# A change to a kernel

A Trainium2 kernel in raw Bass. Each change is traced through the code before it is run; then its result is given, and at the end why.

## The kernel

This version passes the check below. Parts that the changes do not touch are left out, as marked.

~~~python
import concourse.bass as bass
from concourse import mybir
from contextlib import ExitStack
def xattn_moe_kernel(nc, x, ctx, mask, Ws, W, w, b, Wcw, bcw, Wcb, bcb, gate_w, gate_b, w1, b1, w2, b2, out):
    fp32 = mybir.dt.float32
    i32 = mybir.dt.int32
    u32 = mybir.dt.uint32
    f32r = mybir.dt.float32r
    ALU = mybir.AluOpType
    ACT = mybir.ActivationFunctionType
    X = mybir.AxisListType.X
    ds = bass.ds
    P = 128
    B, S, D = x.shape
    T = ctx.shape[1]
    E, _, FF = w1.shape
    DC = D // P
    NI = S // P
    NF = FF // P
    TOK = B * S
    CAP = -(-5 * TOK // (4 * E))
    NS = CAP // P
    assert NS * P == CAP and NF % 8 == 0 and B % 2 == 0
    G = 4
    NG = -(-T // G)
    TP = NG * G
    HB_ = B // 2
    EPS = 1e-5
    NEG = 1e30
    BIG = 1.0e6
    MAGIC = 1597463007.0
    PAY = D + 4
    QF = 2
    NU = NF // QF
    NW = 4
    assert NU % 2 == 0 and NS == NW + 1 and NU >= 4
    buf = nc.dram_tensor("dispatched", (E * CAP, PAY), fp32, kind="Internal").ap()
    out_rows = out.rearrange("b s d -> (b s) d")
    st = ExitStack()
    with st:
        def sb(name, shape, dt=fp32):
            return st.enter_context(nc.sbuf_tensor(name, shape, dt))
        def sem(name):
            return st.enter_context(nc.semaphore(name))
        def phase():
            return st.enter_context(ExitStack())
        def part(stack, name, shape, dt=fp32):
            return stack.enter_context(nc.sbuf_tensor(name, shape, dt))[(slice(None),) * len(shape)]
        b1T = sb("b1T", [P, E * NF])
        tiles_ctl = sb("tiles_ctl", [1, E], i32)
        slot_idx = [sb(f"slot_idx{k}", [P, NI], u32) for k in (0, 1)]
        ident = sb("ident", [P, P])
# ... lines 53 to 93 left out
        lgd = sb("lgd", [P, NI, E])
        lraw = [sb(f"lraw{k}", [P, 3, NI, E]) for k in (0, 1)]
        counts_in = sb("counts_in", [P, 3, NI, E])
        lge = sb("lge", [P, NI, E])
# ... lines 98 to 103 left out
        pos = sb("pos", [P, 5, NI])
        out_idx = sb("out_idx", [P, NS], u32)
        load_n = sb("load_n", [1, 3, E])
        tile_edge = sb("tile_edge", [1, E, NS - 1])
        past_tile = sb("past_tile", [1, E, NS - 1])
        attention = phase()
        prelude = phase()
        Ws_sb = part(prelude, "Ws_sb", [P, DC, D])
        ctx_sb = part(prelude, "ctx_sb", [T, B, D])
        perm = part(prelude, "perm", [T, B, T])
        wc_wide = part(prelude, "wc_wide", [P, 2, DC, P])
        ctxT = part(prelude, "ctxT", [P, DC, B, T])
        maskw = part(prelude, "maskw", [T, B, P])
        b1rows = part(prelude, "b1rows", [E * NF, P])
        gw_rows = part(prelude, "gw_rows", [E, D])
        W_sb = part(prelude, "W_sb", [P, DC, D])
        blank = part(prelude, "blank", [P, PAY])
        prelude.close()
        h_ring = part(attention, "h_ring", [P, G, DC, S])
        partial = part(attention, "partial", [P, 2, S])
        rho_rows = part(attention, "rho_rows", [G, S])
        logit_rows = part(attention, "logit_rows", [E, S])
        z = part(attention, "z", [P, NI, T])
        pw = part(attention, "pw", [P, 2, NI, T])
        pay = [part(attention, f"pay{k}", [P, NI, PAY]) for k in (0, 1)]
        W_high = part(attention, "W_high", [P, DC, D], f32r)
        W_low = part(attention, "W_low", [P, DC, D], f32r)
        xn = part(attention, "xn", [P, NI, D])
        xnT_high = part(attention, "xnT_high", [P, DC, S], f32r)
        xnT_low = part(attention, "xnT_low", [P, DC, S], f32r)
        featT = [part(attention, f"featT{k}", [P, DC, S]) for k in (0, 1)]
        txtT = part(attention, "txtT", [P, DC, B, TP])
        bias_row = part(attention, "bias_row", [P, B, T])
        cw_row = part(attention, "cw_row", [P, B, T])
        cb_row = part(attention, "cb_row", [P, B, T])
        x_all = part(attention, "x_all", [P, B, NI, D])
        attention.close()
        experts = phase()
        w1s = [part(experts, f"w1s{k}", [P, DC, QF * P]) for k in (0, 1)]
        w2s = [part(experts, f"w2s{k}", [P, QF, D]) for k in (0, 1)]
        xin = part(experts, "xin", [P, 2, NS, PAY])
        hx = [part(experts, f"hx{k}", [P, D]) for k in (0, 1)]
        y_out = part(experts, "y_out", [P, NS, D])
        b2wide = part(experts, "b2wide", [P, 2, D])
        relu_out = part(experts, "relu_out", [P, QF, CAP])
        xh = part(experts, "xh", [P, 2, DC, CAP], f32r)
        xl = part(experts, "xl", [P, 2, DC, CAP], f32r)
        w1h = [part(experts, f"w1h{k}", [P, DC, QF * P], f32r) for k in (0, 1)]
        w1l = [part(experts, f"w1l{k}", [P, DC, QF * P], f32r) for k in (0, 1)]
        w2h = [part(experts, f"w2h{k}", [P, QF, D], f32r) for k in (0, 1)]
        w2l = [part(experts, f"w2l{k}", [P, QF, D], f32r) for k in (0, 1)]
        hh = [part(experts, f"hh{k}", [P, QF, CAP], f32r) for k in (0, 1)]
        hl = [part(experts, f"hl{k}", [P, QF, CAP], f32r) for k in (0, 1)]
        PS = st.enter_context(nc.psum_tensor("PS", [P, 8, 512], fp32))
        bankA = [PS[:, q, :] for q in (0, 1, 6, 7)]
        bankP = [PS[:, 2, :], PS[:, 3, :]]
        bankR = PS[0:G, 2:4, :]
        bankT = PS[:, 4, :]
        bankL = PS[:, 5, :]
        bankY = PS[:, 0:NS, :]
        bankH = [PS[:, 5, :], PS[:, 6, :]]
        bankH4 = PS[:, 7, :]
        s_const = sem("const_built")
        s_mask = sem("mask_loaded")
        s_ctx = sem("keys_loaded")
        s_Ws = sem("key_projection_loaded")
        s_ldw = sem("small_weights_loaded")
        s_ldW = sem("W_loaded")
        s_x = [sem(f"x_loaded_{n}") for n in range(B)]
        s_blank = sem("slots_blanked")
        s_pre = sem("prelude_dve_step")
        s_preA = sem("prelude_bank_filled")
        s_preF = sem("prelude_bank_read")
        s_preA2 = sem("attended_keys_counted")
        s_perm = sem("permutations_built")
        s_gw = sem("gate_weights_transposed")
        s_gwr = sem("gate_weights_in_sbuf")
        s_wide = sem("wide_columns_built")
        s_ctl = sem("group_counts_ready")
        s_ln = sem("ln_chain")
        s_xn = sem("xn_ready")
        s_xnhigh = sem("xnT_high_parts_ready")
        s_Wsplit = sem("W_split")
        s_clear = sem("psum_cleared")
        s_afull = sem("bankA_filled")
        s_afree = sem("bankA_read")
        s_h = sem("tanh_ready")
# ... lines 191 to 203 left out
        s_lraw = sem("raw_logits_ready")
        s_lread = sem("bankL_read")
# ... lines 206 to 208 left out
        s_lnx = sem("x_statistics_ready")
# ... lines 210 to 241 left out
        s_yo = sem("expert_rows_written")
        rawL = bankL[:, 0:NI * E].rearrange("p (i e) -> p i e", i=NI)
        cntL = bankL[:, NI * E:3 * NI * E].rearrange("p (q i e) -> p q i e", q=2, i=NI)
        def z_half(rows, hf):
            return rows[:, hf * HB_:(hf + 1) * HB_, :].rearrange("p b t -> p (b t)")
        WIDE = NW * P
        HP = QF + 1
        FILLS = [s for p in range(NU // 2 - 1) for s in (p, p + 2)]
        assert sorted(set(FILLS)) == list(range(NS))
        PRE_FILLS = B + 2 + 4 + 2 * DC + 1
        EPI_STEPS = 31
        RUN_STEPS = 14
        def wait_apart(engine, semaphore, value):
            value = value if isinstance(value, int) else engine.to_reg(value)
            engine.wait_ge(s_const, 1)
            engine.wait_ge(semaphore, value)
        block = st.enter_context(nc.Block())
        @block.sync
        def _(sp):
            def load_x(n):
                sp.dma_start(x_all[:, n, :, :], x[n].rearrange("(i p) d -> p i d", p=P)).then_inc(s_x[n], 16)
# ... lines 263 to 265 left out
            sp.dma_start(ctx_sb, ctx.rearrange("b t d -> t b d")).then_inc(s_ctx, 16)
            sp.dma_start(W_sb[:, :, :], W.rearrange("(c p) e -> p c e", p=P)).then_inc(s_ldW, 16)
            sp.dma_start(Ws_sb, Ws.rearrange("(c p) e -> p c e", p=P)).then_inc(s_Ws, 16)
            for n in range(1, B):
                load_x(n)
            def load_w1(e, i, k):
                sp.dma_start(w1s[k][:, :, :], w1[ds(e, 1), :, ds(i * QF * P, QF * P)]
                             .rearrange("e (c p) f -> p (e c) f", p=P)).then_inc(s_w1[k], 16)
            def load_w2(e, i, k):
                sp.dma_start(w2s[k][:, :, :], w2[ds(e, 1), ds(i * QF * P, QF * P), :]
                             .rearrange("e (g p) d -> p (e g) d", p=P)).then_inc(s_w2[k], 16)
            def batch(bb, k):
                sp.wait_ge(s_x2, bb + 1)
                sp.dma_start(out[bb].rearrange("(i p) d -> p i d", p=P), pay[k][:, :, 0:D]).then_inc(s_store[k], 16)
# ... lines 280 to 286 left out
            def load_rows(e):
                sp.dma_start(xin[:, ds(e % 2, 1), :, :].rearrange("p k s d -> p (k s) d"),
                             buf[ds(e * CAP, CAP), :].rearrange("(s p) d -> p s d", p=P)).then_inc(s_xin, 16)
                sp.dma_start(b2wide[:, ds(e % 2, 1), :].rearrange("p k d -> p (k d)"),
                             b2[ds(e, 1), :].broadcast_to([P, D])).then_inc(s_b2, 16)
# ... lines 292 to 294 left out
            for k in (0, 1):
                sp.wait_ge(s_store[k], HB_ * 16 + 16)
            load_rows(0)
            def expert(e, last):
                def ahead(j, i, k, e_to, i_to, rows=False):
                    sp.wait_ge(s_w1l, j + 1)
                    load_w1(e_to, i_to, k)
                    if rows:
                        sp.wait_ge(s_yr, e * NS + 1)
                        load_rows(e + 1)
                    sp.wait_ge(s_w2l, j + 1)
                    load_w2(e_to, i_to, k)
# ... lines 307 to 317 left out
            for k in (0, 1):
                sp.wait_ge(s_store[k], HB_ * 16 + 16)
            sp.wait_ge(s_yo, E * NS * 16)
            sp.wait_ge(s_blank, 16)
        @block.gpsimd
        def _(pool):
            pool.memset(ones[:, :], 1.0).then_inc(s_const, 1)
            pool.memset(ident[:, :], 0.0).then_inc(s_const, 1)
            pool.memset(blank[:, :], 0.0).then_inc(s_const, 1)
            pool.memset(onesel[:, :, :], 0.0).then_inc(s_const, 1)
# ... lines 328 to 354 left out
            pool.wait_ge(s_const, 17)
            pool.wait_ge(s_ldw, 9 * 16)
            pool.wait_ge(s_x[B - 1], 16)
            pool.dma_start(buf.rearrange("(s p) d -> p s d", p=P),
# ... lines 359 to 361 left out
            def batch(bb, k):
                wait_apart(pool, s_lread, bb + 3)
                step = 0
                def link(ins):
                    nonlocal step
                    step += 1
                    ins.then_inc(s_run, 1)
                    wait_apart(pool, s_run, bb * RUN_STEPS + step)
# ... lines 370 to 400 left out
            for k in (0, 1):
                pool.wait_ge(s_store[k], HB_ * 16 + 16)
            with pool.Fori(0, E) as e:
                for s in range(NS):
# ... lines 405 to 411 left out
        def _(act):
            act.dma_start(gw_rows[:, :], gate_w).then_inc(s_ldw, 16)
            act.dma_start(b1rows[:, :], b1.rearrange("e (f p) -> (e f) p", p=P)).then_inc(s_ldw, 16)
            act.dma_start(w_col[:, :], w.rearrange("(c p) o -> p (c o)", p=P),
                          allow_slow_non_contiguous=True).then_inc(s_ldw, 16)
            act.dma_start(b_col[:, :], b.rearrange("o (c p) -> p (o c)", p=P),
                          allow_slow_non_contiguous=True).then_inc(s_ldw, 16)
            act.dma_start(wc_col[:, 0, :], Wcw.rearrange("o (c p) -> p (o c)", p=P),
                          allow_slow_non_contiguous=True).then_inc(s_ldw, 16)
            act.dma_start(wc_col[:, 1, :], Wcb.rearrange("o (c p) -> p (o c)", p=P),
                          allow_slow_non_contiguous=True).then_inc(s_ldw, 16)
            act.dma_start(bc_col[:, 0:1], bcw.rearrange("(a o) -> a o", a=1).broadcast_to([P, 1])).then_inc(s_ldw, 16)
            act.dma_start(bc_col[:, 1:2], bcb.rearrange("(a o) -> a o", a=1).broadcast_to([P, 1])).then_inc(s_ldw, 16)
            act.dma_start(gb_row[:, :], gate_b.rearrange("(a o) -> a o", a=1).broadcast_to([P, E])).then_inc(s_ldw, 16)
            act.wait_ge(s_ldW, 16)
            act.activation(W_high[:, :, :], W_sb[:, :, :], ACT.Copy).then_inc(s_Wsplit, 1)
            def x_highs(n):
                for c in range(DC):
                    wait_apart(act, s_afull, n * 2 * DC + c + 1)
                    act.activation(xnT_high[:, c, :], bankA[c], ACT.Copy).then_inc(s_xnhigh, 1)
            def column(tensor, n, i):
                return tensor[:, ds(n, 1), i:i + 1].rearrange("p b i -> p (b i)")
            def normalise(n):
                wait_apart(act, s_afull, n * 2 * DC - DC)
                for i in range(NI):
                    ins = act.activation(xn[:, i, :], x_all[:, ds(n, 1), i, :].rearrange("p b d -> p (b d)"),
                                         ACT.Identity, bias=column(shift_x, n, i),
                                         scale=column(rstd_x.bitcast(fp32), n, i))
                ins.then_inc(s_xn, 1)
            x_highs(0)
            f = 0
            def filled():
                nonlocal f
                f += 1
                act.wait_ge(s_preA, f)
                return bankP[(f - 1) % 2]
            for n in range(B):
                bk = filled()
                act.activation(ctxT[:, :, n, :], bk[:, 0:DC * T].rearrange("p (c t) -> p c t", c=DC),
                               ACT.Copy).then_inc(s_preF, 1)
            for hf in (0, 1):
                bk = filled()
                act.activation(z_half(bias_row, hf), bk[:, 0:HB_ * T], ACT.Copy).then_inc(s_preF, 1)
            for which in (cw_row, cb_row):
                for hf in (0, 1):
                    bk = filled()
                    act.activation(z_half(which, hf), bk[:, 0:HB_ * T], ACT.Copy).then_inc(s_preF, 1)
            act.wait_ge(s_ldw, 9 * 16)
            for c in range(DC):
                for hf in (0, 1):
                    bk = filled()
                    act.activation(txtT[:, c, hf * HB_:(hf + 1) * HB_, 0:T],
                                   bk[:, 0:HB_ * T].rearrange("p (b t) -> p b t", b=HB_),
                                   ACT.Identity, bias=b_col[:, c:c + 1]).then_inc(s_preF, 1)
            bk = filled()
            act.activation(b1T[:, :], bk[:, 0:E * NF], ACT.Copy).then_inc(s_preF, 1)
            assert f == PRE_FILLS
            act.wait_ge(s_preF, PRE_FILLS)
            x_highs(1)
            act.wait_ge(s_lnx, 2)
            act.wait_ge(s_ctl, 1)
            def gate_exp(bb):
                act.wait_ge(s_lgd, bb + 1)
                act.activation(lge[:, :, :], lgd[:, :, :], ACT.Exp).then_inc(s_lge, 1)
            def batch(bb, k, last):
                n = act.value_load(ctl[0:1, 0, ds(bb, 1)], min_val=1, max_val=NG)
                k0 = act.value_load(ctl[0:1, 1, ds(bb, 1)], min_val=0, max_val=B * NG)
                if not last:
                    normalise(bb + 2)
                wait_apart(act, s_afree, 2 * DC * (bb + 1))
                with act.Fori(0, n) as g:
# ... lines 483 to 488 left out
                if not last:
                    x_highs(bb + 2)
                act.wait_ge(s_zs, bb + 1)
                act.activation(z[:, :, :], z[:, :, :], ACT.Exp).then_inc(s_exp, 1)
                gate_exp(bb)
                act.wait_ge(s_wsin, bb + 1)
                for m in (0, 1):
                    act.activation(ws[:, m, :], ws_in[:, m, :], ACT.Tanh, bias=bc_col[:, m:m + 1]).then_inc(s_ws, 1)
            with act.Fori(0, HB_ - 1) as i:
                for k in (0, 1):
                    batch(2 * i + k, k, False)
# ... lines 500 to 503 left out
            def w1_high(j, k, n):
                act.wait_ge(s_w1[k], (n + 1) * 16)
                act.wait_ge(s_up, HP * j + HP)
                act.activation(w1h[k][:, :, :], w1s[k][:, :, :], ACT.Copy).then_inc(s_w1h, 1)
            def w2_high(j, k, n):
                act.wait_ge(s_w2[k], (n + 1) * 16)
                act.wait_ge(s_dn, j + 1)
                act.activation(w2h[k][:, :, :], w2s[k][:, :, :], ACT.Copy).then_inc(s_w2h, 1)
            def hidden(j):
                for m in range(HP):
                    act.wait_ge(s_hl, HP * j + m + 1)
                    wait_apart(act, s_up, HP * (j + 2) + m + 1)
                    for f in ([m] if m < QF else range(QF)):
                        src, cols = (bankH[f], slice(0, WIDE)) if m < QF else                             (bankH4[:, f * P:(f + 1) * P], slice(WIDE, CAP))
                        ins = act.activation(relu_out[:, f, cols], src, ACT.Relu, bias=b1T[:, ds(j * QF + f, 1)])
                    ins.then_inc(s_hf, 1)
            def x_high(fill, e, s, bank):
                act.wait_ge(s_xf, fill + 1)
                act.activation(xh[:, ds(e % 2, 1), :, ds(s * P, P)].rearrange("p k c n -> p (k c) n"),
                               bankH[bank].rearrange("p (c n) -> p c n", c=DC), ACT.Copy).then_inc(s_xh, 1)
            w1_high(0, 0, 0)
            for n, s in enumerate(FILLS):
                x_high(n, 0, s, n % 2)
            def first_turn(e):
                w1_high(e * NU + 1, 1, e * (NU // 2))
                hidden(e * NU)
                w2_high(e * NU, 0, e * (NU // 2))
# ... lines 531 to 568 left out
        def _(dve):
            def wait(engine, semaphore, value):
                engine.wait_ge(semaphore, value)
            class Chain:
                def __init__(self, semaphore, base):
                    self.semaphore, self.base, self.n = semaphore, base, 0
                def link(self, ins, apart=False):
                    self.n += 1
                    ins.then_inc(self.semaphore, 1)
                    (wait_apart if apart else wait)(dve, self.semaphore, self.base + self.n)
            dve.sem_inc(s_rfree, 1)
            dve.sem_inc(s_hfree, G)
# ... lines 581 to 616 left out
            def rsqrt(chain, y_bits, var, n):
                v, t0, t1 = rsq_v[:, n, :], rsq_t[:, 0, n, :], rsq_t[:, 1, n, :]
                y = y_bits.bitcast(fp32)
                chain.link(dve.tensor_scalar(v, var, EPS, None, ALU.add))
                chain.link(dve.tensor_scalar(y_bits, v.bitcast(i32), -0.5, MAGIC, ALU.mult, ALU.add))
                for _ in range(3):
                    chain.link(dve.tensor_tensor(t0, y, y, ALU.mult))
                    chain.link(dve.scalar_tensor_tensor(t1, t0, -0.5, v, ALU.mult, ALU.mult))
                    chain.link(dve.scalar_tensor_tensor(y, t1, 1.5, y, ALU.add, ALU.mult))
                return y, v
            def moments(chain, batches):
                for n in batches:
                    dve.wait_ge(s_x[n], 16)
                    for i in range(NI):
                        ins = dve.bn_stats(ln_st[:, n, i, :], x_all[:, n, i, :])
                chain.link(ins)
                for n in batches:
                    for i in range(NI):
                        ins = dve.bn_aggr(ln_mv[:, n, i, :], ln_st[:, n, i, :])
                chain.link(ins)
                some = slice(batches[0], batches[-1] + 1)
                dve.tensor_copy(mean_x[:, some, :], ln_mv[:, some, :, 0])
                chain.link(dve.tensor_copy(var_x[:, some, :], ln_mv[:, some, :, 1]))
                y, v = rsqrt(chain, rstd_x[:, some, :], var_x[:, some, :], some)
                dve.scalar_tensor_tensor(shift_x[:, some, :], mean_x[:, some, :], -1.0, y, ALU.mult, ALU.mult)
                chain.link(dve.tensor_tensor(std_x[:, some, :], v, y, ALU.mult))
                dve.sem_inc(s_lnx, 1)
            def one(tensor, n):
                return tensor[:, ds(n, 1), :].rearrange("p b i -> p (b i)")
            def normalise(n):
                for i in range(NI):
                    ins = dve.tensor_scalar(xn[:, i, :], x_all[:, ds(n, 1), i, :].rearrange("p b d -> p (b d)"),
                                            one(mean_x, n)[:, i:i + 1], one(rstd_x.bitcast(fp32), n)[:, i:i + 1],
                                            ALU.subtract, ALU.mult)
                ins.then_inc(s_xn, 1)
            def x_lows(n):
                for c in range(DC):
                    wait_apart(dve, s_xnhigh, n * DC + c + 1)
                    dve.tensor_tensor(xnT_low[:, c, :], bankA[c], xnT_high[:, c, :].bitcast(fp32), ALU.subtract)\
                       .then_inc(s_afree, 1)
            def logit_evac(n):
                wait_apart(dve, s_lprod, n + 1)
                dve.tensor_copy(logit_rows[:, :], bankL[0:E, :]).then_inc(s_lrows, 1)
            def evac_f(n, k, c):
                wait_apart(dve, s_afull, n * 2 * DC + DC + c + 1)
                dve.tensor_copy(featT[k][:, c, :], bankA[c]).then_inc(s_afree, 1)
            moments(pre, [0])
            normalise(0)
            dve.wait_ge(s_Wsplit, 1)
            dve.tensor_tensor(W_low[:, :, :], W_sb[:, :, :], W_high[:, :, :].bitcast(fp32), ALU.subtract)\
               .then_inc(s_Wsplit, 1)
            x_lows(0)
            dve.wait_ge(s_ldw, 9 * 16)
            for m in (0, 1):
                for c in range(DC):
                    dve.tensor_scalar(wc_wide[:, m, c, :], ones[:, :], wc_col[:, m, c:c + 1], None, ALU.mult)
            dve.tensor_scalar(wsel[:, :, :], onesel[:, :, :], w_col[:, 0:1], None, ALU.mult).then_inc(s_wide, 1)
            for c in range(DC):
                evac_f(0, 0, c)
            dve.wait_ge(s_gw, 1)
            gate_psum = bankP[1][:, 0:DC * E].rearrange("p (c e) -> p c e", c=DC)
            pre.link(dve.tensor_copy(gwT_high[:, :, :], gate_psum))
            dve.tensor_tensor(gwT_low[:, :, :], gate_psum, gwT_high[:, :, :].bitcast(fp32), ALU.subtract)\
               .then_inc(s_gwr, 1)
            logit_evac(0)
            moments(pre, list(range(1, B)))
            dve.wait_ge(s_lraw, 1)
            dve.tensor_copy(lraw[0][:, 0, :, :], rawL).then_inc(s_lread, 1)
            normalise(1)
            dve.wait_ge(s_preF, B + 2)
            pre.link(dve.tensor_scalar(bias_row[:, :, :], bias_row[:, :, :], -1.0, NEG, ALU.add, ALU.mult))
            dve.wait_ge(s_preF, B + 6)
            x_lows(1)
            logit_evac(1)
            dve.wait_ge(s_lraw, 2)
            dve.tensor_copy(lraw[1][:, 0, :, :], rawL).then_inc(s_lread, 1)
            def groups(bb, k, next_features):
                n = dve.value_load(ctl[0:1, 0, ds(bb, 1)], min_val=1, max_val=NG)
                k0 = dve.value_load(ctl[0:1, 1, ds(bb, 1)], min_val=0, max_val=B * NG)
                if next_features:
                    for c in range(DC):
                        evac_f(bb + 1, 1 - k, c)
                with dve.Fori(0, n) as g:
                    kk = k0 + g
                    for t in range(G):
                        dve.wait_ge(s_h, kk * G + t + 1)
                        dve.wait_ge(s_hfree, kk * G + t + 3)
                        chain = Chain(s_gch, kk * 2 * G + 2 * t)
                        part = partial[:, t % 2, :]
                        chain.link(dve.tensor_scalar(part, h_ring[:, t, 1, :], w_col[:, 1:2], None, ALU.mult))
                        chain.link(dve.scalar_tensor_tensor(part, h_ring[:, t, 2, :], w_col[:, 2:3], part,
                                                            ALU.mult, ALU.add))
                        dve.scalar_tensor_tensor(part, h_ring[:, t, 3, :], w_col[:, 3:4], part,
                                                 ALU.mult, ALU.add).then_inc(s_sum, 1)
                        if t == 0:
                            rows(kk + bb, kk)
                rows(k0 + n + bb, k0 + n)
                dve.wait_ge(s_row, k0 + n + bb + 2)
            def rows(copy, kk):
                dve.wait_ge(s_hfree, kk * G + G)
                dve.wait_ge(s_row, copy + 1)
                dve.tensor_copy(rho_rows[:, :], bankR[:, ds((kk + 1) % 2, 1), :].rearrange("p a f -> p (a f)"))\
                   .then_inc(s_rfree, 1)
            def gates_of_experts(bb, k):
                dve.wait_ge(s_lge, bb + 1)
                dve.tensor_reduce(psum_e[:, :], lge[:, :, :], X, ALU.add).then_inc(s_gsum, 1)
                wait_apart(dve, s_gsum, bb + 1)
                dve.reciprocal(pay[k][:, :, D + 2], psum_e[:, :]).then_inc(s_slot, 1)
            def epilogue(bb, ib, k, last):
                ep = Chain(s_ep, bb * EPI_STEPS)
                rT = bankT.rearrange("p (i t) -> p i t", i=NI)[:, :, G:G + T]
                def key_row(r):
                    return r[:, ds(bb, 1), :].broadcast_to([P, NI, T])
# ... lines 730 to 785 left out
                if not last:
                    dve.wait_ge(s_lraw, bb + 3)
                    dve.tensor_copy(lraw[k][:, 0, :, :], rawL)
                dve.tensor_copy(counts_in[:, 1:3, :, :], cntL).then_inc(s_lread, 1)
                assert ep.n == EPI_STEPS, ep.n
            dve.sem_inc(s_row, 1)
# ... lines 792 to 806 left out
            fin.link(dve.tensor_reduce(load_n[:, 1, :], past_tile[:, :, :], X, ALU.add))
            dve.tensor_scalar(tiles_ctl[:, :], load_n[:, 1, :], 1.0, None, ALU.add).then_inc(s_tiles, 1)
            dve.memset(PS[:, :, :], 0.0).then_inc(s_clear, 1)
            def rows_of(e):
                return xin[:, ds(e % 2, 1), :, :].rearrange("p k s d -> p (k s) d")
            def w1_low(j, k):
                dve.wait_ge(s_w1h, j + 1)
                dve.tensor_tensor(w1l[k][:, :, :], w1s[k][:, :, :], w1h[k][:, :, :].bitcast(fp32), ALU.subtract)\
                   .then_inc(s_w1l, 1)
            def w2_low(j, k):
                dve.wait_ge(s_w2h, j + 1)
                dve.tensor_tensor(w2l[k][:, :, :], w2s[k][:, :, :], w2h[k][:, :, :].bitcast(fp32), ALU.subtract)\
                   .then_inc(s_w2l, 1)
            def hidden(j, k):
                for m in range(HP):
                    part_of = (slice(None), m, slice(0, WIDE)) if m < QF else (slice(None), slice(None), slice(WIDE, CAP))
                    src, high, low = relu_out[part_of], hh[k][part_of], hl[k][part_of]
                    dve.wait_ge(s_dn, j + 1)
                    dve.wait_ge(s_hf, HP * (j + 1) + m + 1)
                    dve.tensor_copy(high, src).then_inc(s_hh, 1)
                    dve.wait_ge(s_hh, HP * j + m + 1)
                    dve.tensor_tensor(low, src, high.bitcast(fp32), ALU.subtract).then_inc(s_hl, 1)
            def x_rows(fill, e, s, b):
                dve.wait_ge(s_xin, (e + 1) * 16)
                if fill is not None:
                    dve.wait_ge(s_xf, fill - 1)
                rows = rows_of(e)
                tile = lambda a, z: rows[:, ds(s, 1), a:z].rearrange("p s d -> p (s d)")
                dve.tensor_scalar(hx[b][:, :], tile(0, D), tile(D, D + 1), tile(D + 1, D + 2),
                                  ALU.subtract, ALU.mult).then_inc(s_hx, 1)
            def x_low(fill, e, s, bank):
                dve.wait_ge(s_xh, fill + 1)
                cols = [q[:, ds(e % 2, 1), :, ds(s * P, P)].rearrange("p k c n -> p (k c) n") for q in (xh, xl)]
                dve.tensor_tensor(cols[1], bankH[bank].rearrange("p (c n) -> p c n", c=DC), cols[0].bitcast(fp32),
                                  ALU.subtract).then_inc(s_xl, 1)
            def residual(e):
                dve.wait_ge(s_b2, (e + 1) * 16)
                dve.wait_ge(s_yfree, e + 1)
                rows = rows_of(e)
                b2e = b2wide[:, ds(e % 2, 1), :].rearrange("p k d -> p (k d)")
                for s in range(NS):
                    dve.scalar_tensor_tensor(y_out[:, s, :], b2e, rows[:, s, D + 2:D + 3], rows[:, s, 0:D],
                                             ALU.mult, ALU.add)
                dve.tensor_copy(out_idx[:, :], rows[:, :, D + 3]).then_inc(s_u, 1)
            def finish(e):
                rows = rows_of(e)
                dve.wait_ge(s_u, e + 1)
                dve.wait_ge(s_dn, (e + 1) * NU + 2)
                for s in range(NS):
                    dve.scalar_tensor_tensor(y_out[:, s, :], bankY[:, s, :], rows[:, s, D + 2:D + 3], y_out[:, s, :],
                                             ALU.mult, ALU.add).then_inc(s_yr, 1)
            def first_turn(e):
                w1_low(e * NU + 1, 1)
                hidden(e * NU, 0)
                w2_low(e * NU, 0)
# ... lines 862 to 898 left out
        def _(pe):
# ... lines 900 to 903 left out
            def transposed(n):
                pe.wait_ge(s_xn, n + 1)
                for c in range(DC):
                    if not (isinstance(n, int) and n == 0):
                        wait_apart(pe, s_afree, n * 2 * DC - DC + c + 1)
                    for i in range(NI):
                        ins = pe.transpose(bankA[c][:, i * P:(i + 1) * P], xn[:, i, c * P:(c + 1) * P], ident[:, :])
                    ins.then_inc(s_afull, 1)
            def logit_products(n):
                if not (isinstance(n, int) and n == 0):
                    pe.wait_ge(s_lread, n)
                wait_apart(pe, s_xnhigh, n * DC + DC)
                for m, (gt, xt) in enumerate(((gwT_high, xnT_high), (gwT_low, xnT_high), (gwT_high, xnT_low))):
                    if m == 2:
                        wait_apart(pe, s_afree, n * 2 * DC + DC)
                    for c in range(DC):
                        ins = pe.matmul(bankL[0:E, :], gt[:, c, :], xt[:, c, :],
                                        start=(m == 0 and c == 0), stop=(m == 2 and c == DC - 1))
                ins.then_inc(s_lprod, 1)
            def raw_logits(n):
                wait_apart(pe, s_lrows, n + 1)
                for i in range(NI):
                    ins = pe.matmul(bankL[:, i * E:(i + 1) * E], logit_rows[:, i * P:(i + 1) * P],
                                    ident[0:E, 0:E], start=True, stop=True)
                ins.then_inc(s_lraw, 1)
            def project(n, chunks):
                wait_apart(pe, s_afree, n * 2 * DC + DC)
                for c2 in chunks:
                    for m, (wt, xt) in enumerate(((W_high, xnT_high), (W_low, xnT_high), (W_high, xnT_low))):
                        for c in range(DC):
                            ins = pe.matmul(bankA[c2], wt[:, c, c2 * P:(c2 + 1) * P], xt[:, c, :],
                                            start=(m == 0 and c == 0), stop=(m == 2 and c == DC - 1))
                    ins.then_inc(s_afull, 1)
            transposed(0)
            pe.wait_ge(s_Wsplit, 2)
            project(0, range(DC))
            pe.wait_ge(s_ldw, 9 * 16)
            for c in range(DC):
                ins = pe.transpose(bankP[1][:, c * E:(c + 1) * E], gw_rows[:, c * P:(c + 1) * P], ident[0:E, 0:E])
            ins.then_inc(s_gw, 1)
            pe.wait_ge(s_gwr, 1)
            logit_products(0)
            raw_logits(0)
            pe.wait_ge(s_ctx, 16)
            pe.wait_ge(s_perm, 1)
            f = 0
            def bank():
                nonlocal f
                f += 1
                if f > 2:
                    pe.wait_ge(s_preF, f - 2)
                return bankP[(f - 1) % 2]
            for n in range(B):
                bk = bank()
                for c in range(DC):
                    ins = pe.matmul(bk[:, c * T:(c + 1) * T], ctx_sb[:, n, c * P:(c + 1) * P], perm[:, n, :],
                                    start=True, stop=True)
                ins.then_inc(s_preA, 1)
            for hf in (0, 1):
                bk = bank()
                for n in range(HB_):
                    ins = pe.matmul(bk[:, n * T:(n + 1) * T], maskw[:, hf * HB_ + n, :], perm[:, hf * HB_ + n, :],
                                    start=True, stop=True)
                ins.then_inc(s_preA, 1)
            def keys(c, hf):
                return ctxT[:, c, hf * HB_:(hf + 1) * HB_, :].rearrange("p b t -> p (b t)")
            pe.wait_ge(s_wide, 1)
            pe.wait_ge(s_preF, B)
            for m in (0, 1):
                for hf in (0, 1):
                    bk = bank()
                    for c in range(DC):
                        ins = pe.matmul(bk[:, 0:HB_ * T], wc_wide[:, m, c, :], keys(c, hf),
                                        start=(c == 0), stop=(c == DC - 1))
                    ins.then_inc(s_preA, 1)
            pe.wait_ge(s_Ws, 16)
            for c2 in range(DC):
                for hf in (0, 1):
                    bk = bank()
                    for c in range(DC):
                        ins = pe.matmul(bk[:, 0:HB_ * T], Ws_sb[:, c, c2 * P:(c2 + 1) * P], keys(c, hf),
                                        start=(c == 0), stop=(c == DC - 1))
                    ins.then_inc(s_preA, 1)
            bk = bank()
            pe.transpose(bk[:, 0:E * NF], b1rows[:, :], ident[:, :]).then_inc(s_preA, 1)
            assert f == PRE_FILLS
            pe.wait_ge(s_preF, PRE_FILLS)
            transposed(1)
            logit_products(1)
            project(1, range(DC - 1))
            raw_logits(1)
            pe.wait_ge(s_ctl, 1)
            def tokens_first(copy, g):
                wait_apart(pe, s_rfree, copy + 2)
                for i in range(NI):
                    ins = pe.matmul(bankT[:, ds(g * G + i * P, G)], rho_rows[:, i * P:(i + 1) * P],
                                    ident[0:G, 0:G], start=True, stop=True)
                ins.then_inc(s_row, 1)
            def batch(bb, k, last, next_features=True):
                n = pe.value_load(ctl[0:1, 0, ds(bb, 1)], min_val=1, max_val=NG)
                k0 = pe.value_load(ctl[0:1, 1, ds(bb, 1)], min_val=0, max_val=B * NG)
                if next_features:
                    project(bb + 1, [DC - 1])
                with pe.Fori(0, n) as g:
                    kk = k0 + g
                    pe.wait_ge(s_rfree, kk + bb + 1)
                    bk = bankR[:, ds(kk % 2, 1), :].rearrange("p a f -> p (a f)")
                    for t in range(G):
                        wait_apart(pe, s_h, kk * G + t + 1)
                        pe.matmul(bk, wsel[:, t, :], h_ring[:, t, 0, :], start=(t == 0), stop=False)
                        wait_apart(pe, s_sum, kk * G + t + 1)
                        pe.matmul(bk, onesel[:, t, :], partial[:, t % 2, :], start=False,
                                  stop=(t == G - 1)).then_inc(s_hfree, 1)
                        if t == 0:
# ... lines 1018 to 1024 left out
                pe.wait_ge(s_oh, bb + 1)
                pe.wait_ge(s_lread, bb + 2)
                oh = onehot[:, :, :].rearrange("p i e -> p (i e)")
                pe.matmul(bankL[:, NI * E:2 * NI * E], triu[:, :], oh, start=True, stop=True)
# ... lines 1029 to 1036 left out
            def by_tiles(n, emit):
                with pe.If(n < NW):
                    emit(NW - 1)
                with pe.Else():
                    with pe.If(n < NS):
                        emit(NW)
                    with pe.Else():
                        emit(NS)
            def fill(n, b, j=None):
                pe.wait_ge(s_hx, n + 1)
                if j is None:
                    if n > 1:
                        pe.wait_ge(s_xl, n - 1)
                else:
                    pe.wait_ge(s_hf, HP * (j + 1) + b + 1)
                for c in range(DC):
                    ins = pe.transpose(bankH[b][:, c * P:(c + 1) * P], hx[b][:, c * P:(c + 1) * P], ident[:, :])
                ins.then_inc(s_xf, 1)
            def up(e, j, k, n, fills):
                pe.wait_ge(s_w1l, j + 1)
                pe.wait_ge(s_xl, fills)
                pe.wait_ge(s_hf, HP * (j + 1))
                def product(dst, f, a, z):
                    for c in range(DC):
                        for m, (wt, xt) in enumerate(((w1h, xh), (w1h, xl), (w1l, xh))):
                            ins = pe.matmul(dst, wt[k][:, c, f * P:(f + 1) * P],
                                            xt[:, ds(e % 2, 1), c, a:z].rearrange("p k n -> p (k n)"),
                                            start=(c == 0 and m == 0), stop=(c == DC - 1 and m == 2))
                    return ins
                def emit(tiles):
                    wide = min(tiles, NW) * P
                    for f in range(QF):
                        product(bankH[f][:, 0:wide], f, 0, wide).then_inc(s_up, 1)
                    if tiles > NW:
                        for f in range(QF):
                            ins = product(bankH4[:, f * P:(f + 1) * P], f, WIDE, CAP)
                        ins.then_inc(s_up, 1)
                    else:
                        pe.matmul(bankH4[:, 0:P], w1h[k][:, 0, 0:P],
                                  xh[:, ds(e % 2, 1), 0, WIDE:CAP].rearrange("p k n -> p (k n)"),
                                  start=True, stop=True).then_inc(s_up, 1)
                by_tiles(n, emit)
            def down(j, k, n, first=False, between=None):
                pe.wait_ge(s_w2l, j + 1)
                pe.wait_ge(s_hl, HP * (j + 2))
                def emit(tiles):
                    for f in range(QF):
                        if f == QF - 1 and between is not None:
                            between()
                        for s in range(tiles):
                            for m, (ht, wt) in enumerate(((hh, w2h), (hh, w2l), (hl, w2h))):
                                ins = pe.matmul(bankY[:, s, :], ht[k][:, f, s * P:(s + 1) * P], wt[k][:, f, :],
                                                start=(first and f == 0 and m == 0), stop=True,
                                                skip_group_check=True)
                    ins.then_inc(s_dn, 1)
# ... lines 1092 to 1098 left out
                def pair(j, b):
                    up(e, j, 0, n, b)
                    if not last:
                        fill(b, 0, j)
                    down(j - 1, 1, n, between=None if last else lambda: fill(b + 1, 1, j))
                    up(e, j + 1, 1, n, base if last else b + 2)
                    down(j, 0, n)
# ... lines 1106 to 1118 left out
_INS = ['x', 'ctx_1024', 'mask_BxS2_ik0', 'L0_xattn_Ws', 'L0_xattn_W', 'L0_xattn_w', 'L0_xattn_b', 'L0_xattn_Wcw',
        'L0_xattn_bcw', 'L0_xattn_Wcb', 'L0_xattn_bcb', 'L0_ffn_gate_w', 'L0_ffn_gate_b', 'L0_ffn_w1', 'L0_ffn_b1',
        'L0_ffn_w2', 'L0_ffn_b2']
def kernel(**inputs):
# ... lines 1123 to 1128 left out
    for name in _INS:
        a = _np.ascontiguousarray(inputs[name])
        arrays[f"in_{name}_dram"] = a
        args.append(nc.dram_tensor(f"in_{name}_dram", a.shape, _mybir.dt.from_np(a.dtype), kind="ExternalInput").ap())
    shape = inputs['x'].shape
    out = nc.dram_tensor("out_0_dram", shape, _mybir.dt.float32, kind="ExternalOutput").ap()
# ... lines 1135 to 1138 left out
~~~

## The check

Each version is built for the chip and then run in the instruction-level simulator with its race detector on. The run must end, and the outputs must be finite and agree with the reference within bounds. A version can fail by a data race, a semaphore race, a deadlock, NaN or inf, wrong values, a read of memory that it has not written, or a refusal by the build. The simulator fills memory that was never written with NaN and refuses most reads of bytes that still belong to an earlier tile.

## Change 1, to the kernel above

~~~diff
--- before.py
+++ after.py
@@ -110,22 +110,22 @@
         prelude = phase()
         Ws_sb = part(prelude, "Ws_sb", [P, DC, D])
         ctx_sb = part(prelude, "ctx_sb", [T, B, D])
+        W_sb = part(prelude, "W_sb", [P, DC, D])
         perm = part(prelude, "perm", [T, B, T])
         wc_wide = part(prelude, "wc_wide", [P, 2, DC, P])
         ctxT = part(prelude, "ctxT", [P, DC, B, T])
         maskw = part(prelude, "maskw", [T, B, P])
         b1rows = part(prelude, "b1rows", [E * NF, P])
         gw_rows = part(prelude, "gw_rows", [E, D])
-        W_sb = part(prelude, "W_sb", [P, DC, D])
         blank = part(prelude, "blank", [P, PAY])
         prelude.close()
         h_ring = part(attention, "h_ring", [P, G, DC, S])
         partial = part(attention, "partial", [P, 2, S])
         rho_rows = part(attention, "rho_rows", [G, S])
-        logit_rows = part(attention, "logit_rows", [E, S])
         z = part(attention, "z", [P, NI, T])
         pw = part(attention, "pw", [P, 2, NI, T])
         pay = [part(attention, f"pay{k}", [P, NI, PAY]) for k in (0, 1)]
+        logit_rows = part(attention, "logit_rows", [E, S])
         W_high = part(attention, "W_high", [P, DC, D], f32r)
         W_low = part(attention, "W_low", [P, DC, D], f32r)
         xn = part(attention, "xn", [P, NI, D])
@@ -174,6 +174,7 @@
         s_pre = sem("prelude_dve_step")
         s_preA = sem("prelude_bank_filled")
         s_preF = sem("prelude_bank_read")
+        s_lateF = sem("gates_and_b1_read")
         s_preA2 = sem("attended_keys_counted")
         s_perm = sem("permutations_built")
         s_gw = sem("gate_weights_transposed")
@@ -248,7 +249,7 @@
         HP = QF + 1
         FILLS = [s for p in range(NU // 2 - 1) for s in (p, p + 2)]
         assert sorted(set(FILLS)) == list(range(NS))
-        PRE_FILLS = B + 2 + 4 + 2 * DC + 1
+        PRE_FILLS = B + 2 + 2 * DC
         EPI_STEPS = 31
         RUN_STEPS = 14
         def wait_apart(engine, semaphore, value):
@@ -423,8 +424,6 @@
             act.dma_start(bc_col[:, 0:1], bcw.rearrange("(a o) -> a o", a=1).broadcast_to([P, 1])).then_inc(s_ldw, 16)
             act.dma_start(bc_col[:, 1:2], bcb.rearrange("(a o) -> a o", a=1).broadcast_to([P, 1])).then_inc(s_ldw, 16)
             act.dma_start(gb_row[:, :], gate_b.rearrange("(a o) -> a o", a=1).broadcast_to([P, E])).then_inc(s_ldw, 16)
-            act.wait_ge(s_ldW, 16)
-            act.activation(W_high[:, :, :], W_sb[:, :, :], ACT.Copy).then_inc(s_Wsplit, 1)
             def x_highs(n):
                 for c in range(DC):
                     wait_apart(act, s_afull, n * 2 * DC + c + 1)
@@ -438,7 +437,6 @@
                                          ACT.Identity, bias=column(shift_x, n, i),
                                          scale=column(rstd_x.bitcast(fp32), n, i))
                 ins.then_inc(s_xn, 1)
-            x_highs(0)
             f = 0
             def filled():
                 nonlocal f
@@ -452,10 +450,8 @@
             for hf in (0, 1):
                 bk = filled()
                 act.activation(z_half(bias_row, hf), bk[:, 0:HB_ * T], ACT.Copy).then_inc(s_preF, 1)
-            for which in (cw_row, cb_row):
-                for hf in (0, 1):
-                    bk = filled()
-                    act.activation(z_half(which, hf), bk[:, 0:HB_ * T], ACT.Copy).then_inc(s_preF, 1)
+            act.wait_ge(s_ldW, 16)
+            act.activation(W_high[:, :, :], W_sb[:, :, :], ACT.Copy).then_inc(s_Wsplit, 1)
             act.wait_ge(s_ldw, 9 * 16)
             for c in range(DC):
                 for hf in (0, 1):
@@ -463,12 +459,12 @@
                     act.activation(txtT[:, c, hf * HB_:(hf + 1) * HB_, 0:T],
                                    bk[:, 0:HB_ * T].rearrange("p (b t) -> p b t", b=HB_),
                                    ACT.Identity, bias=b_col[:, c:c + 1]).then_inc(s_preF, 1)
-            bk = filled()
-            act.activation(b1T[:, :], bk[:, 0:E * NF], ACT.Copy).then_inc(s_preF, 1)
             assert f == PRE_FILLS
             act.wait_ge(s_preF, PRE_FILLS)
+            x_highs(0)
+            act.wait_ge(s_Wsplit, 2)
             x_highs(1)
-            act.wait_ge(s_lnx, 2)
+            act.wait_ge(s_lnx, 3)
             act.wait_ge(s_ctl, 1)
             def gate_exp(bb):
                 act.wait_ge(s_lgd, bb + 1)
@@ -514,7 +510,7 @@
                     act.wait_ge(s_hl, HP * j + m + 1)
                     wait_apart(act, s_up, HP * (j + 2) + m + 1)
                     for f in ([m] if m < QF else range(QF)):
-                        src, cols = (bankH[f], slice(0, WIDE)) if m < QF else                             (bankH4[:, f * P:(f + 1) * P], slice(WIDE, CAP))
+                        src, cols = (bankH[f], slice(0, WIDE)) if m < QF else                             (bankH4[:, (2 * f + 1) * P:(2 * f + 2) * P], slice(WIDE, CAP))
                         ins = act.activation(relu_out[:, f, cols], src, ACT.Relu, bias=b1T[:, ds(j * QF + f, 1)])
                     ins.then_inc(s_hf, 1)
             def x_high(fill, e, s, bank):
@@ -660,17 +656,26 @@
             def evac_f(n, k, c):
                 wait_apart(dve, s_afull, n * 2 * DC + DC + c + 1)
                 dve.tensor_copy(featT[k][:, c, :], bankA[c]).then_inc(s_afree, 1)
+            def read_raw(n):
+                dve.wait_ge(s_lraw, n + 1)
+                dve.tensor_copy(lraw[n][:, 0, :, :], rawL).then_inc(s_lread, 1)
             moments(pre, [0])
             normalise(0)
+            moments(pre, [1])
             dve.wait_ge(s_Wsplit, 1)
             dve.tensor_tensor(W_low[:, :, :], W_sb[:, :, :], W_high[:, :, :].bitcast(fp32), ALU.subtract)\
                .then_inc(s_Wsplit, 1)
-            x_lows(0)
             dve.wait_ge(s_ldw, 9 * 16)
             for m in (0, 1):
                 for c in range(DC):
                     dve.tensor_scalar(wc_wide[:, m, c, :], ones[:, :], wc_col[:, m, c:c + 1], None, ALU.mult)
             dve.tensor_scalar(wsel[:, :, :], onesel[:, :, :], w_col[:, 0:1], None, ALU.mult).then_inc(s_wide, 1)
+            moments(pre, list(range(2, B)))
+            x_lows(0)
+            dve.wait_ge(s_afull, DC)
+            normalise(1)
+            dve.wait_ge(s_preF, B + 2)
+            pre.link(dve.tensor_scalar(bias_row[:, :, :], bias_row[:, :, :], -1.0, NEG, ALU.add, ALU.mult))
             for c in range(DC):
                 evac_f(0, 0, c)
             dve.wait_ge(s_gw, 1)
@@ -679,17 +684,18 @@
             dve.tensor_tensor(gwT_low[:, :, :], gate_psum, gwT_high[:, :, :].bitcast(fp32), ALU.subtract)\
                .then_inc(s_gwr, 1)
             logit_evac(0)
-            moments(pre, list(range(1, B)))
-            dve.wait_ge(s_lraw, 1)
-            dve.tensor_copy(lraw[0][:, 0, :, :], rawL).then_inc(s_lread, 1)
-            normalise(1)
-            dve.wait_ge(s_preF, B + 2)
-            pre.link(dve.tensor_scalar(bias_row[:, :, :], bias_row[:, :, :], -1.0, NEG, ALU.add, ALU.mult))
-            dve.wait_ge(s_preF, B + 6)
+            read_raw(0)
             x_lows(1)
             logit_evac(1)
-            dve.wait_ge(s_lraw, 2)
-            dve.tensor_copy(lraw[1][:, 0, :, :], rawL).then_inc(s_lread, 1)
+            read_raw(1)
+            late = 0
+            for which in (cw_row, cb_row):
+                for hf in (0, 1):
+                    late += 1
+                    dve.wait_ge(s_preA, PRE_FILLS + late)
+                    dve.tensor_copy(z_half(which, hf), bankP[late % 2][:, 0:HB_ * T]).then_inc(s_lateF, 1)
+            dve.wait_ge(s_preA, PRE_FILLS + late + 1)
+            dve.tensor_copy(b1T[:, :], bankP[(late + 1) % 2][:, 0:E * NF]).then_inc(s_lateF, 1)
             def groups(bb, k, next_features):
                 n = dve.value_load(ctl[0:1, 0, ds(bb, 1)], min_val=1, max_val=NG)
                 k0 = dve.value_load(ctl[0:1, 1, ds(bb, 1)], min_val=0, max_val=B * NG)
@@ -934,16 +940,6 @@
                             ins = pe.matmul(bankA[c2], wt[:, c, c2 * P:(c2 + 1) * P], xt[:, c, :],
                                             start=(m == 0 and c == 0), stop=(m == 2 and c == DC - 1))
                     ins.then_inc(s_afull, 1)
-            transposed(0)
-            pe.wait_ge(s_Wsplit, 2)
-            project(0, range(DC))
-            pe.wait_ge(s_ldw, 9 * 16)
-            for c in range(DC):
-                ins = pe.transpose(bankP[1][:, c * E:(c + 1) * E], gw_rows[:, c * P:(c + 1) * P], ident[0:E, 0:E])
-            ins.then_inc(s_gw, 1)
-            pe.wait_ge(s_gwr, 1)
-            logit_products(0)
-            raw_logits(0)
             pe.wait_ge(s_ctx, 16)
             pe.wait_ge(s_perm, 1)
             f = 0
@@ -967,15 +963,7 @@
                 ins.then_inc(s_preA, 1)
             def keys(c, hf):
                 return ctxT[:, c, hf * HB_:(hf + 1) * HB_, :].rearrange("p b t -> p (b t)")
-            pe.wait_ge(s_wide, 1)
             pe.wait_ge(s_preF, B)
-            for m in (0, 1):
-                for hf in (0, 1):
-                    bk = bank()
-                    for c in range(DC):
-                        ins = pe.matmul(bk[:, 0:HB_ * T], wc_wide[:, m, c, :], keys(c, hf),
-                                        start=(c == 0), stop=(c == DC - 1))
-                    ins.then_inc(s_preA, 1)
             pe.wait_ge(s_Ws, 16)
             for c2 in range(DC):
                 for hf in (0, 1):
@@ -984,14 +972,36 @@
                         ins = pe.matmul(bk[:, 0:HB_ * T], Ws_sb[:, c, c2 * P:(c2 + 1) * P], keys(c, hf),
                                         start=(c == 0), stop=(c == DC - 1))
                     ins.then_inc(s_preA, 1)
-            bk = bank()
-            pe.transpose(bk[:, 0:E * NF], b1rows[:, :], ident[:, :]).then_inc(s_preA, 1)
             assert f == PRE_FILLS
+            transposed(0)
+            pe.wait_ge(s_Wsplit, 2)
+            project(0, range(DC))
+            pe.wait_ge(s_ldw, 9 * 16)
             pe.wait_ge(s_preF, PRE_FILLS)
+            for c in range(DC):
+                ins = pe.transpose(bankP[1][:, c * E:(c + 1) * E], gw_rows[:, c * P:(c + 1) * P], ident[0:E, 0:E])
+            ins.then_inc(s_gw, 1)
+            pe.wait_ge(s_gwr, 1)
+            logit_products(0)
+            raw_logits(0)
             transposed(1)
             logit_products(1)
             project(1, range(DC - 1))
             raw_logits(1)
+            pe.wait_ge(s_wide, 1)
+            late = 0
+            for m in (0, 1):
+                for hf in (0, 1):
+                    late += 1
+                    if late > 2:
+                        pe.wait_ge(s_lateF, late - 2)
+                    for c in range(DC):
+                        ins = pe.matmul(bankP[late % 2][:, 0:HB_ * T], wc_wide[:, m, c, :], keys(c, hf),
+                                        start=(c == 0), stop=(c == DC - 1))
+                    ins.then_inc(s_preA, 1)
+            pe.wait_ge(s_lateF, late - 1)
+            pe.transpose(bankP[(late + 1) % 2][:, 0:E * NF], b1rows[:, :], ident[:, :]).then_inc(s_preA, 1)
+            pe.wait_ge(s_lateF, late + 1)
             pe.wait_ge(s_ctl, 1)
             def tokens_first(copy, g):
                 wait_apart(pe, s_rfree, copy + 2)
@@ -1069,7 +1079,7 @@
                         product(bankH[f][:, 0:wide], f, 0, wide).then_inc(s_up, 1)
                     if tiles > NW:
                         for f in range(QF):
-                            ins = product(bankH4[:, f * P:(f + 1) * P], f, WIDE, CAP)
+                            ins = product(bankH4[:, 2 * f * P:(2 * f + 2) * P], f, WIDE - P, CAP)
                         ins.then_inc(s_up, 1)
                     else:
                         pe.matmul(bankH4[:, 0:P], w1h[k][:, 0, 0:P],
~~~

### Trace

1. Hunks in the diff's order.
- `W_sb` moves up behind `ctx_sb` in the prelude stack. `logit_rows` moves behind `pay` in the attention stack, which reuses the same bytes.
- New semaphore `s_lateF`. `PRE_FILLS` drops the four cw/cb fills and the b1 fill.
- ACT: `W_high` moves after fill B+2, `x_highs(0)` moves after all the fills, an `s_Wsplit` 2 wait is added, and the `s_lnx` wait goes 2→3. The cw/cb/b1T copies leave ACT.
- ACT `hidden` reads `bankH4` at `(2f+1)P`.
- DVE: moments are split [0], [1], [2..]. `x_lows(0)`, `normalise(1)` and the bias_row step are reordered. `read_raw` is added, and late copies write cw_row, cb_row and b1T.
- PE: the key fills come first, then batch 0, gates, batch 1 and the late fills through `bankP`.
- PE `up`: the fifth tile's product becomes 256 columns wide.

2. Shapes. `w_col[:, 3:4]` is the last chunk and the chunks fill `bankA`, so DC=4, D=512, S=512, NI=4. `NS == 5` gives CAP=640, so TOK/E=512 and B=E. `b1rows` is transposed with the full `ident`, so E*NF=128. The FILLS assert with NU=8 gives NF=16, E=8, B=8. T is not printed, and `HB_*T` and `G+T` must fit 512 and 128.

3. Prelude addresses per partition: Ws_sb 0–8192, ctx_sb –24576, W_sb –32768, then perm (32T), wc_wide 4096, ctxT (128T), maskw 4096, b1rows 512, gw_rows 2048, blank 2064. The end is 45584+160T. Attention: h_ring 0–32768, partial –36864, rho_rows –38912, z (16T), pw (32T), two pays of 8256, ending at about 55424+48T, where `logit_rows` starts.

4. Does h_ring overwrite prelude bytes still needed by the late fills? It covers exactly Ws_sb, ctx_sb and W_sb. wc_wide, ctxT and b1rows all lie above 32768. ACT writes h_ring only after `act.wait_ge(s_preF, PRE_FILLS)`, which covers the PE reads of Ws_sb and ctx_sb. The new `act.wait_ge(s_Wsplit, 2)` covers ACT's and DVE's reads of W_sb. Closed.

5. Does `logit_evac(0)` write into live prelude bytes? It now runs while ctxT, wc_wide and b1rows are still to be read. `logit_rows` clears the prelude when 55424+48T ≥ 45584+160T, that is T ≤ 87. For T=77 it starts at 59136 and the prelude ends at 57904. For a T somewhat above 87 only the tail of `blank` would be met. T is not printed, so a small doubt stays. W_high keeps its old offset.

6. Do partial, rho_rows, z, pw or pay hit wc_wide, ctxT or b1rows too early? DVE writes partial and rho_rows in `groups`, after its own waits on `s_preA` up to PRE_FILLS+5, which follow PE's last read of wc_wide, ctxT and b1rows. The printed pay and z writers come after DVE's groups or `s_zs`. The pool's batch waits `s_lread` 3, and the third count comes from the epilogue. Parts of batch and epilogue are left out.

7. Fill counts. PRE_FILLS = 8+2+8 = 18. PE makes 8 ctx, 2 mask and 8 Ws fills; ACT reads the same order. Fill 18 uses `bankP[1]`. The gate transposes into `bankP[1]` come after `pe.wait_ge(s_preF, PRE_FILLS)`, so that bank has been read. DVE reads it and raises `s_gwr`, for which PE waits.

8. Late fills: 1→bank index 1, 2→0, 3→1 after `s_lateF` 1, 4→0 after 2, and b1 → `bankP[5 % 2]` = 1 after `s_lateF` 3. DVE waits `s_preA` 19, 20, 21, 22, 23 and reads the same indices. PE then waits for 5 before bankR reuses these banks. No reader and writer share a bank, and the counts agree with both loops.

9. Deadlock? PE's first 18 fills need ctx, perm, Ws and ACT only. ACT after fill 10 needs `s_ldW`, a DMA already issued, then finishes the fills. DVE waits `s_Wsplit` 1 from ACT, makes W_low, wc_wide and moments, and stops at `x_lows(0)`. PE transposes batch 0 on `s_xn` 1, given earlier; ACT gives `s_xnhigh` 1–4; DVE gives `s_afree` 4; PE's `project(0)` needs `s_afree` 4 and `s_Wsplit` 2. DVE's bias step needs `s_preF` 10, already past. The four evacs bring `s_afree` to 8. Gates, `logit_products(0)`, `logit_evac(0)`, `raw_logits(0)` and `read_raw(0)` follow one another on both engines. `transposed(1)` needs `s_afree` 5–8 and `s_xn` 2, `logit_products(1)` needs `s_lread` 1, its third part `s_afree` 12 from `x_lows(1)`. No cycle.

10. Is xn overwritten by `normalise(1)` while PE still transposes batch 0? `dve.wait_ge(s_afull, DC)` stands before it, and the fourth increment is on the last transpose. xnT_high for batch 1 waits `s_afull` 9, raised by a transpose that follows `project(0)` and `logit_products(0)`; the Trainium skill's TensorE page says matmuls start and complete in program order. xnT_low follows through `s_xnhigh`. DVE's read of old xnT_high is behind PE's `s_afree` waits.

11. logit_rows for batch 1: DVE has waited `s_lraw` 1 in `read_raw(0)`, so PE's reads are done. Batch 2+ statistics: `moments` now raises `s_lnx` three times and ACT waits 3.

12. DVE writes cw_row and cb_row and reads them later itself through `key_row`. The Trainium skill's VectorE page warns that the DRAIN after every DVE op does not make a same-engine read-after-write safe. Is there a wait? PE waits `s_lateF` 5 before any batch matmul, and DVE at t=2 of the first group waits `s_hfree` 5, one more than the initial G=4, so it needs a PE increment after that wait. b1T reaches ACT through PE's `s_up`.

13. rows(0,0) reads bank 3 over 512 columns before any rho is there. The same was read before the change with the same widest fill, its result lands in bankT columns 0:G, and rT begins at G. The writer of bank 3 is ordered by `s_preA` 23.

14. Fifth tile: `product(bankH4[:, 2fP:(2f+2)P], f, 384, 640)` writes 256 columns, f=0 in 0–255, f=1 in 256–511, one bank in all. The half for 512–640 is the second, at `(2f+1)P`, which ACT reads: right. xh columns 384–511 are already read by the wide products behind the same `s_xl` wait. Both groups run one after the other, and f=1's start clears bits, not data.

15. With four tiles or fewer the dummy matmul writes only 0:P, while ACT now reads 128–255 and 384–511. Are these unwritten? `dve.memset(PS[:, :, :], 0.0)` filled them beforehand, so they are finite, and `down` uses only `range(tiles)`, so columns 512–639 are dropped.

16. Weighing: the order, counts and banks close. The riskiest new access is the early `logit_rows` write beside live prelude bytes, closed by its place after `pay` for T ≤ 87. Left-out waits on `s_pre` or `s_preF` values remain a small risk. The forecast is a pass.

Verdict before the run: it passes the check (chance of passing: 83 in 100).

### Result

The version passed the check.

## Why change 1 passed

A near version read memory that it had not written, or went out of bounds:

~~~text
RuntimeError: Attempt to read data for sbuf tensor ctxT (id: 73) accessed memory that's potentially conflicting with
  - logit_rows (line 48, 
~~~

From that version to this one:

~~~diff
--- before.py
+++ after.py
@@ -123,8 +123,8 @@
         partial = part(attention, "partial", [P, 2, S])
         rho_rows = part(attention, "rho_rows", [G, S])
-        logit_rows = part(attention, "logit_rows", [E, S])
         z = part(attention, "z", [P, NI, T])
         pw = part(attention, "pw", [P, 2, NI, T])
         pay = [part(attention, f"pay{k}", [P, NI, PAY]) for k in (0, 1)]
+        logit_rows = part(attention, "logit_rows", [E, S])
         W_high = part(attention, "W_high", [P, DC, D], f32r)
         W_low = part(attention, "W_low", [P, DC, D], f32r)
~~~

The most fragile place is the delayed reading of `ctxT`. The change moves the cw/cb products, which read it through `keys(c, hf)`, behind both batches' logits. `logit_evac(0)` and `logit_evac(1)` therefore write `logit_rows` while `ctxT` is still needed.

With D = S = 512 and B = 8, `ctxT` lies at 36864+32T to 36864+160T per partition. In the near version `logit_rows` follows `rho_rows`, at 38912 to 40960. These ranges meet for every T from 13 to 127. The message names that pair: a read of `ctxT` conflicting with `logit_rows`. The reader is likely the late PE matmul.

In this version `logit_rows = part(attention, "logit_rows", [E, S])` comes after `pay`, at about 55424+48T. `G:G+T` inside a 128-column slot keeps T at 124 or less, so it starts past both `ctxT` and `b1rows`, which ends at 41472+160T.

The kernel before the change was protected by order: `raw_logits(0)` preceded the key fills, and batch 1's logits followed `pe.wait_ge(s_preF, PRE_FILLS)`.

The rule comes from the code and the message: two stacks share bytes, so a later tile may be written only after the earlier tile's last read, unless its own reads are all done before the earlier tile is first written.

On a chip. No chip run of this version is shown, and a pass in the simulator leaves that open.

The trace in hindsight. The forecast was right. Step 5 decided it: it asked whether `logit_evac(0)` writes into live prelude bytes, and its offsets 55424+48T and 45584+160T recount to within a few bytes, and T ≤ 87 correctly.

Step 6 rested partly on left-out lines of batch and epilogue, and step 13 leaned on the same read in the passing kernel. The simulator's pass settles the step 5 doubt about T and the step 16 doubt about hidden waits for this run only.

To carry over. When reads of a buffer are moved later in a kernel whose phases share bytes, compute the byte ranges of every tile of the next phase that is written before the moved reads.
